# A change to a kernel

A Trainium2 kernel in raw Bass. Each change is traced through the code before it is run; then its result is given, and at the end why.

## The inputs

The reference program's inputs, by name, type and shape:

~~~text
x: float32 [2708, 512]
adj: int32 [2708, 2708]
L0_gnn_w_self: float32 [512, 512]
L0_gnn_w_neigh: float32 [512, 512]
L1_gnn_W_self: float32 [512, 512]
L1_gnn_b_self: float32 [512]
L1_gnn_W_nb: float32 [512, 512]
L1_gnn_b_nb: float32 [512]
L1_gnn_W_comb: float32 [1024, 512]
L1_gnn_b_comb: float32 [512]
L2_gnn_W_nb: float32 [512, 512]
L2_gnn_b_nb: float32 [512]
L2_gnn_W_line: float32 [512, 512]
L2_gnn_b_line: float32 [512]
L3_gnn_W: float32 [8, 512, 64]
L3_gnn_a1: float32 [8, 64]
L3_gnn_a2: float32 [8, 64]
~~~

## The kernel

This version passes the check below. Parts that the changes do not touch are left out, as marked.

~~~python
import concourse.bass as bass
from concourse import mybir
from contextlib import ExitStack
DT = mybir.dt
ALU = mybir.AluOpType
ACT = mybir.ActivationFunctionType
AX = mybir.AxisListType
RMAX = bass.bass_isa.ReduceOp.max
P = 128
N = 2708
D = 512
NT = (N + P - 1) // P
NP = NT * P
TAIL = N - (NT - 1) * P
KT = D // P
H, O = 8, 64
OC = O + 1
MC = 96
PB = D // MC
NB = (NT + PB - 1) // PB
KEEP = 64
EPS = 1e-5
H_SCALE = 2.0 ** 11
W_SCALE = 2.0 ** 8
Y_SCALE = 2.0 ** 8
UNSCALE = 1.0 / (H_SCALE * W_SCALE)
EDGE = 2.0
def pipeline(eng, stages, period=2, begin=None, until=None):
    high, low = max(l for l, _ in stages), min(l for l, _ in stages)
    first, last = period - low, NT - 2 - high
    turns = max(0, (last - first + 1) // period)
    def step(u, base):
        for lead, fn in stages:
            if isinstance(u, int):
                if 0 <= u + lead < NT:
                    fn(u + lead, (u + lead) % period)
            else:
                fn(u + lead, (base + lead) % period)
    for u in range(-high if begin is None else begin, first if until is None else until):
        step(u, u)
    if until is not None:
        return
    if turns > 0:
        with eng.Fori(first, first + (turns - 1) * period + 1, period) as u:
            for k in range(period):
                step(u + k, first + k)
    for u in range(first + turns * period, NT - low):
        step(u, u)
def inner(t, least):
    return not isinstance(t, int) or t >= least
def gnn_program(nc, x_in, adj, w_self0, w_neigh0, w_self1, b_self1, w_nb1, b_nb1, w_comb, b_comb,
                w_nb2, b_nb2, w_line2, b_line2, w3, a1, a2, out):
    ctx = ExitStack()
    with ctx:
        f32, f16, bf16, u8, i32 = DT.float32, DT.float16, DT.bfloat16, DT.uint8, DT.int32
        def sb(name, shape, dt):
            return ctx.enter_context(nc.sbuf_tensor(name, shape, dt))
        sems = {}
        def S(name):
            if name not in sems:
                sems[name] = ctx.enter_context(nc.semaphore(name))
            return sems[name]
        w_parts = nc.dram_tensor("w_parts", [5, P, 2 * KT * D], f16).ap()
        self_rows = nc.dram_tensor("self_rows", [NT, P, D], f32).ap()
        h0_row = nc.dram_tensor("h0_row", [NT, P], f32).ap()
        ratio_rows = nc.dram_tensor("ratio_rows", [H * NT, P], f32).ap()
        ratio_flat = ratio_rows.rearrange("a b -> (a b)")
        V = sb("neigh_code", [P, NT, NP], u8)
        X = sb("residual", [P, NT, D], f32)
        Yr = sb("products", [P, NT * H * OC + MC - OC], f32)
        Z = sb("arena", [P, 14080], f32)
        SMALL = sb("small", [P, 416], f32)
        def carve(region, byte, shape, dt):
            size = {f32: 4, i32: 4, f16: 2, bf16: 2, u8: 1}[dt]
            count = 1
            for n in shape:
                count *= n
            v = region[:, byte // 4: byte // 4 + (count * size + 3) // 4].bitcast(dt)
            if len(shape) == 1:
                return v
            names = "abcd"[:len(shape)]
            return v.rearrange(f"p ({' '.join(names)}) -> p {' '.join(names)}", **dict(zip(names[1:], shape[1:])))
# ... lines 83 to 85 left out
        Y = Yr[:, 0:NT * D].bitcast(f16).rearrange("p (t s n) -> p t s n", s=2, n=D)
# ... lines 87 to 127 left out
        wh_sum = tmpb
        raw = carve(Xf, 0, [5, KT, D], f32)
        a12 = carve(Xf, 40960, [2, D], f32)
        wc = carve(Vf, 0, [2, KT, D], f32)
# ... lines 132 to 145 left out
        has = carve(SMALL, 440, [NT], f32)
# ... lines 147 to 154 left out
        before = carve(SMALL, 1048, [NT + P], bf16)
        tri = carve(SMALL, 1348, [P], bf16)
        PS = ctx.enter_context(nc.psum_tensor("PS", [P, 8, D], f32))
# ... lines 158 to 164 left out
        def everyone(eng, k):
            eng.drain().then_inc(S("phase"), 1)
            eng.wait_ge(S("phase"), 4 * k)
        SPLITS = [(0, 0, 0), (1, 1, 1), (2, 3, 2), (3, 4, 0), (4, 5, 0)]
        MATRIX = [m for _, m, _ in SPLITS]
        MATS = {1: [1, 3], 2: [4, 5], 3: [2]}
        def parts_of(m):
            return Wt[:, 0] if m == 0 else parts[m % 2]
        def rows(k):
            return P if k < NT - 1 else TAIL
        def parity_count(t, s):
            return 8 * (t - s) + 16
        def adj_count(t, s4):
            return 4 * (t - s4) + 16
        def unit(h2, hh, jt):
            return (2 * h2 + hh) * NT + jt
        def head_col(region, h2, hh, jt):
            return region[:, :, :].rearrange("p h t -> p (h t)")[:, bass.ds(unit(h2, hh, jt), 1)]
        def wh_tile(h2, hh, jt):
            return Yr[:, bass.ds(unit(h2, hh, jt) * OC, MC)]
        def heads(eng, work, before=None, extra={}):
            def head(h2, hh):
                n = 2 * h2 + hh
# ... lines 188 to 200 left out
            head(0, 1)
            with eng.Fori(1, H // 2, 1) as h2:
                head(h2, 0)
                head(h2, 1)
            for jt in sorted(extra):
                extra[jt](H - 1)
        def project_dve(dve, l, part="all"):
            b0 = NT * l
            if l >= 2:
                dve.wait_ge(S("g_x"), NT * (l - 2) + 4 if part == "first tiles" else NT * (l - 1))
            def rows_of(t, s):
                return x_stage[:, s, :] if l == 0 else X[:, t, :]
            def add_sums(t, s4):
                dve.wait_ge(S(f"xr{s4}"), adj_count(t, s4))
                dve.scalar_tensor_tensor(tmpa[:, :], biasA[:, :], s_col[:, bass.ds(t, 1)], own0[:, t, :],
                                         ALU.mult, ALU.add).then_inc(S("p_t0"), 1)
            def add_relu(t, s4):
                dve.wait_ge(S("p_t0"), t + 1)
                dve.scalar_tensor_tensor(X[:, t, :], tmpa[:, :], 0.0, X[:, t, :], ALU.max, ALU.add)\
                    .then_inc(S("p_x1"), 1)
            def statistics(t, s4):
                if l == 0:
                    dve.wait_ge(S(f"x{s4}"), adj_count(t, s4))
                if l == 1:
                    dve.wait_ge(S("p_x1"), t + 1)
                dve.memset(spare[:, 0:1], 0.0)
                dve.bn_stats(st6[:, s4 % 2, :], rows_of(t, s4)).then_inc(S("p_st"), 1)
            def variance(t, s4):
                s = s4 % 2
                dve.wait_ge(S("p_st"), b0 + t + 1)
                dve.memset(spare[:, 1:2], 0.0)
                dve.bn_aggr(mv[:, s, :], st6[:, s, :]).then_inc(S("p_mv"), 1)
            def add_eps(t, s4):
                s = s4 % 2
                dve.wait_ge(S("p_mv"), b0 + t + 1)
                dve.tensor_scalar_add(veps[:, s, :], mv[:, s, 1:2], EPS).then_inc(S("p_var"), 1)
            def invert(t, s4):
                s = s4 % 2
                dve.wait_ge(S("p_sd"), b0 + t + 1)
                dve.reciprocal(rs[:, s, :], sd[:, s, :]).then_inc(S("p_rs"), 1)
            def normalise_rows(t, s4):
                s = s4 % 2
                dve.wait_ge(S("p_rs"), b0 + t + 1)
                dve.tensor_scalar(xn[:, s, :], rows_of(t, s4), mv[:, s, 0:1], rs[:, s, :], ALU.subtract, ALU.mult)\
                    .then_inc(S("p_xn"), 1)
                if l == 0:
                    dve.wait_ge(S("p_xn"), t + 1)
                    dve.tensor_scalar(h0col[:, bass.ds(t, 1)], xn[:, s, 0:1], 0.0, 1.0 / H_SCALE, ALU.max, ALU.mult)\
                        .then_inc(S("p_h0"), 1)
            def low_part(t, s4):
                s = s4 % 2
                dve.wait_ge(S("p_hi"), b0 + t + 1)
                if inner(t, 2):
                    dve.wait_ge(S("p_tr"), b0 + t - 1)
                dve.scalar_tensor_tensor(h_lo[:, s, :], xn[:, s, :], 0.0, h_hi[:, s, :], ALU.max, ALU.subtract)\
                    .then_inc(S("p_lo"), 1)
            def results(t, s4):
                s = s4 % 2
                if l in (1, 2) and isinstance(t, int) and t == NT - 1:
                    aggregate_dve(dve, l, "first tiles")
                if l < 3:
                    dve.wait_ge(S("p_mm"), b0 + t + 1)
                if l == 1:
                    if inner(t, 2):
                        dve.wait_ge(S(f"own_out{s}"), parity_count(t, s) - 16)
                    dve.scalar_tensor_tensor(stage[:, s, :], PS[:, 2 + s, :], UNSCALE, biasB[:, :],
                                             ALU.mult, ALU.add).then_inc(S("p_own"), 1)
                if l == 2:
                    if inner(t, 1):
                        dve.wait_ge(S("p_q3"), t)
                    dve.scalar_tensor_tensor(tmpa[:, :], PS[:, 2 + s, :], UNSCALE, biasA[:, :],
                                             ALU.mult, ALU.add).then_inc(S("p_q1"), 1)
                    dve.wait_ge(S("p_q1"), t + 1)
                    dve.scalar_tensor_tensor(tmpb[:, :], tmpa[:, :], 0.01, tmpa[:, :], ALU.mult, ALU.max)\
                        .then_inc(S("p_q2"), 1)
                    dve.wait_ge(S("p_q2"), t + 1)
                    dve.tensor_tensor(X[:, t, :], X[:, t, :], tmpb[:, :], ALU.add).then_inc(S("p_q3"), 1)
                if l == 3:
                    dve.wait_ge(S("p_f"), 2 * t + 2)
                    r = rows(t) if isinstance(t, int) else P
                    if inner(t, 1):
                        dve.wait_ge(S("wh_sum"), t)
                    total = wh_sum.rearrange("p (h o) -> p h o", o=O)
                    dve.tensor_tensor(total[0:r], Wh[0:r, :, t, 0:O], total[0:r], ALU.add).then_inc(S("wh_sum"), 1)
                    return
                dve.wait_ge(S("p_yhi"), b0 - NT + t + 1)
                dve.scalar_tensor_tensor(Y[:, t, 1, :], PS[:, 4 + s, :], Y_SCALE * UNSCALE, Y[:, t, 0, :],
                                         ALU.mult, ALU.subtract).then_inc(S("p_free"), 1)
            if l == 1:
                stages = [(4, add_sums), (3, invert), (4, add_relu), (3, normalise_rows), (4, statistics),
                          (2, low_part), (4, variance), (4, add_eps)]
            else:
                stages = [(4, statistics), (3, invert), (4, variance), (3, normalise_rows), (4, add_eps), (2, low_part)]
            if l > 0:
                stages.append((-2 if l == 3 else -1, results))
            if part == "first tiles":
                pipeline(dve, stages, until=0)
            else:
                pipeline(dve, stages, period=4 if l < 2 else 2, begin=0 if part == "rest" else None)
        def project_act(act, l):
            b0 = NT * l
            def deviation(t, s):
                act.wait_ge(S("p_var"), b0 + t + 1)
                act.activation(sd[:, s, :], veps[:, s, :], ACT.Sqrt, scale=1.0 / H_SCALE ** 2).then_inc(S("p_sd"), 1)
            def high_part(t, s):
                act.wait_ge(S("p_xn"), b0 + t + 1)
                if inner(t, 2):
                    act.wait_ge(S("p_tr"), b0 + t - 1)
                act.activation(h_hi[:, s, :], xn[:, s, :], ACT.Relu).then_inc(S("p_hi"), 1)
            def transposed(t, s):
                act.wait_ge(S("p_tr"), b0 + t + 1)
                if inner(t, 2):
                    act.wait_ge(S("p_mm"), b0 + t - 1)
                act.activation(hT[:, s].rearrange("p a b -> p (a b)"), PS[:, s, :].bitcast(f16), ACT.Copy)\
                    .then_inc(S("p_hT"), 1)
            def results(t, s):
                act.wait_ge(S("p_mm"), b0 + t + 1)
                if l == 0:
                    act.activation(own0[:, t, :], PS[:, 2 + s, :], ACT.Copy, scale=UNSCALE).then_inc(S("p_free"), 1)
                elif l < 3:
                    act.activation(Y[:, t, 0, :], PS[:, 4 + s, :], ACT.Copy, scale=Y_SCALE * UNSCALE)\
                        .then_inc(S("p_yhi"), 1)
                else:
                    act.activation(Wh[:, :, t, 0:O], PS[:, 2 + s, :].rearrange("p (h o) -> p h o", o=O), ACT.Copy,
                                   scale=UNSCALE).then_inc(S("p_f"), 1)
                    act.activation(f1[:, :, bass.ds(t, 1)], PS[:, 4 + s, 0:H].unsqueeze(2), ACT.Copy,
                                   scale=UNSCALE).then_inc(S("p_f"), 1)
                    act.activation(f2[:, :, bass.ds(t, 1)], PS[:, 4 + s, H:2 * H].unsqueeze(2), ACT.Copy,
                                   scale=UNSCALE).then_inc(S("p_free"), 1)
            pipeline(act, [(-1, results), (1, transposed), (4, deviation), (3, high_part)])
        def project_pe(pe, l):
            b0 = NT * l
            if l == 0:
                pe.wait_ge(S("w_lo"), 1)
            else:
                pe.wait_ge(S("wt"), 16 * sum(len(MATS[k]) for k in range(1, l + 1)))
            if l == 3:
                pe.wait_ge(S("fw_lo"), 1)
            def turn(t, s):
                pe.wait_ge(S("p_lo"), b0 + t + 1)
                if inner(t, 2):
                    pe.wait_ge(S("p_hT"), b0 + t - 1)
                for part, h in enumerate((h_hi, h_lo)):
                    for k in range(KT):
                        c = part * KT + k
                        ins = pe.transpose(PS[:, s, :].bitcast(f16)[:, c * P:(c + 1) * P],
                                           h[:, s, k * P:(k + 1) * P], ident_h[:, :])
                ins.then_inc(S("p_tr"), 1)
            def products(t, s):
                pe.wait_ge(S("p_hT"), b0 + t + 1)
                if inner(t, 2):
                    pe.wait_ge(S("p_free"), b0 + t - 1)
                outs = [(PS[:, 2 + s, :], lambda part, k: Wt[:, 0, part, k, :])]
                if l in (1, 2):
                    outs.append((PS[:, 4 + s, :], lambda part, k: Wt[:, 1, part, k, :]))
                if l == 3:
                    outs.append((PS[:, 4 + s, 0:2 * H], lambda part, k: Fw[:, part, k, :]))
                for hpart, wparts in ((0, (0, 1)), (1, (0,))):
                    for k in range(KT):
                        for dst, w in outs:
                            for wpart in wparts:
                                ins = pe.matmul(dst, hT[:, s, hpart * KT + k, :], w(wpart, k),
                                                start=hpart == 0 and k == 0 and wpart == 0,
                                                stop=hpart == 1 and k == KT - 1)
                ins.then_inc(S("p_mm"), 1)
            pipeline(pe, [(1, turn), (0, products)])
        def aggregate_dve(dve, l, part="rest"):
            b0 = NT * (l - 1)
            def neighbours(t, s):
                if inner(t, 2):
                    dve.wait_ge(S("g_mm"), b0 + t - 1)
                dve.tensor_scalar(blk[:, s], V[:, :, bass.ts(t, P)], 2.0, None,
                                  ALU.is_ge if l == 1 else ALU.is_equal).then_inc(S("g_blk"), 1)
                if l == 2:
                    dve.tensor_scalar(V[:, :, bass.ts(t, P)], V[:, :, bass.ts(t, P)], 2.0, None, ALU.is_ge)\
                        .then_inc(S("g_v"), 1)
            def update(t, s):
                if isinstance(t, int) and t == NT - 2:
                    project_dve(dve, l + 1, "first tiles")
                dve.wait_ge(S("g_mm"), b0 + t + 1)
                if inner(t, 1):
                    dve.wait_ge(S("g_x"), b0 + t)
                if l == 1:
                    dve.wait_ge(S(f"own_in{s}"), parity_count(t, s))
                    dve.scalar_tensor_tensor(tmpa[:, :], PS[:, 6 + s, :], rdeg[:, bass.ds(t, 1)], stage[:, s, :],
                                             ALU.mult, ALU.add).then_inc(S("g_t1"), 1)
                    dve.wait_ge(S("g_t1"), b0 + t + 1)
                    dve.scalar_tensor_tensor(X[:, t, :], tmpa[:, :], 0.0, X[:, t, :], ALU.max, ALU.add)\
                        .then_inc(S("g_x"), 1)
                else:
                    dve.scalar_tensor_tensor(tmpa[:, :], PS[:, 6 + s, :], rcnt[:, bass.ds(t, 1)], biasC[:, :],
                                             ALU.mult, ALU.add).then_inc(S("g_t1"), 1)
                    dve.wait_ge(S("g_t1"), b0 + t + 1)
                    dve.scalar_tensor_tensor(tmpb[:, :], tmpa[:, :], 0.01, tmpa[:, :], ALU.mult, ALU.max)\
                        .then_inc(S("g_t2"), 1)
                    dve.wait_ge(S("g_t2"), t + 1)
                    dve.scalar_tensor_tensor(X[:, t, :], tmpb[:, :], has[:, bass.ds(t, 1)], X[:, t, :],
                                             ALU.mult, ALU.add).then_inc(S("g_x"), 1)
            if part == "first tiles":
                pipeline(dve, [(1, neighbours), (-1, update)], until=0)
                return
            if l == 2:
                dve.wait_ge(S("p_q3"), NT)
            pipeline(dve, [(1, neighbours), (-1, update)], begin=0)
        def aggregate_pe(pe, l):
            b0 = NT * (l - 1)
            pe.wait_ge(S("p_free"), NT * (l + 1))
            def aggregate(t, s):
                pe.wait_ge(S("g_blk"), b0 + t + 1)
                if inner(t, 2):
                    pe.wait_ge(S("g_t1"), b0 + t - 1)
                for j in range(NT):
                    for part in range(2):
                        ins = pe.matmul(PS[:, 6 + s, :], blk[:, s, j, :], Y[:, j, part, :],
                                        start=j == 0 and part == 0, stop=j == NT - 1 and part == 1)
                ins.then_inc(S("g_mm"), 1)
            pipeline(pe, [(0, aggregate)])
        by_rows = "(t p) k -> p t k"
        @block.sync
        def _(sp):
            sp.dma_start(raw[:, 0], w_self0.rearrange(by_rows, p=P)).then_inc(S("raw0"), 16)
            def load_x(t, s4):
                if inner(t, 4):
                    sp.wait_ge(S("p_xn"), t - 3)
                if isinstance(t, int) and t == NT - 1:
                    sp.dma_start(x_stage[0:TAIL, s4, :], x_in[t * P:N, :]).then_inc(S(f"x{s4}"), 16)
                else:
                    sp.dma_start(x_stage[:, s4, :], x_in[bass.ts(t, P), :]).then_inc(S(f"x{s4}"), 16)
            pipeline(sp, [(0, load_x)], period=4)
            sp.dma_start(raw[:, 1], w_self1.rearrange(by_rows, p=P)).then_inc(S("raw1"), 16)
            sp.dma_start(wc[:, 0], w_comb[0:D, :].rearrange(by_rows, p=P)).then_inc(S("wc0"), 16)
            with nc.allow_non_contiguous_dma(reason="biases as columns"):
                sp.dma_start(bcol[:, 0, :], b_self1.rearrange("(t p) -> p t", p=P)).then_inc(S("bcol"), 16)
                sp.dma_start(bcol[:, 1, :], b_nb1.rearrange("(t p) -> p t", p=P)).then_inc(S("bcol"), 16)
            sp.dma_start(raw[:, 2], w_nb1.rearrange(by_rows, p=P)).then_inc(S("raw2"), 16)
            sp.dma_start(wc[:, 1], w_comb[D:2 * D, :].rearrange(by_rows, p=P)).then_inc(S("wc1"), 16)
            sp.dma_start(biasB[:, :], b_comb.partition_broadcast(P)).then_inc(S("biasB"), 16)
            sp.dma_start(raw[:, 3], w_line2.rearrange(by_rows, p=P)).then_inc(S("raw3"), 16)
            sp.dma_start(raw[:, 4], w_nb2.rearrange(by_rows, p=P)).then_inc(S("raw4"), 16)
            sp.dma_start(a12[:, 0, :], a1.rearrange("h o -> (h o)").partition_broadcast(P)).then_inc(S("a12"), 16)
            sp.dma_start(a12[:, 1, :], a2.rearrange("h o -> (h o)").partition_broadcast(P)).then_inc(S("a12"), 16)
            sp.wait_ge(S("w_tr"), KT)
            sp.dma_start(raw[:, 0], w_neigh0.rearrange(by_rows, p=P)).then_inc(S("raw0"), 16)
            sp.wait_ge(S("h0_sb"), 1)
            sp.dma_start(h0_row[:, :], h0T[0:NT, :]).then_inc(S("h0_dram"), 16)
            sp.wait_ge(S("h0_dram"), 16)
            sp.dma_start(h0_all[:, :], h0_row.rearrange("a b -> (a b)").partition_broadcast(P)).then_inc(S("h0_all"), 16)
            sp.wait_ge(S("w_tr"), 2 * KT)
            for k in range(KT):
                sp.dma_start(raw[:, 1, k, :].rearrange("p (h o) -> p h o", o=O),
                             w3[:, k * P:(k + 1) * P, :].rearrange("h p o -> p h o")).then_inc(S("raw1"), 16)
            for m in (1, 2, 3):
                sp.wait_ge(S("w_lo"), m + 1)
                sp.dma_start(w_parts[m - 1], parts_of(m).rearrange("p a b c -> p (a b c)"))\
                  .then_inc(S(f"w_out{m % 2}"), 16)
            sp.wait_ge(S("fw32"), 1)
            sp.wait_ge(S("rcols"), 1)
            sp.wait_ge(S("w_tr"), 5 * KT)
            def load_adj(t, s):
                if inner(t, 4):
                    sp.wait_ge(S("b_mask"), t - 3)
                    sp.wait_ge(S("b_rowsum"), t - 3)
                    sp.wait_ge(S("b_s"), t - 3)
                if isinstance(t, int) and t == NT - 1:
                    sp.dma_start(adj_in[0:TAIL, s, :], adj[t * P:N, :]).then_inc(S(f"adj{s}"), 16)
                else:
                    sp.dma_start(adj_in[:, s, :], adj[bass.ts(t, P), :]).then_inc(S(f"adj{s}"), 16)
            pipeline(sp, [(0, load_adj)], period=4)
            sp.wait_ge(S("w_out0"), 32)
            sp.wait_ge(S("w_out1"), 48)
            def load_weights(layer):
                for n, m in enumerate(MATS[layer]):
                    sp.dma_start(Wt[:, n].rearrange("p a b c -> p (a b c)"), w_parts[m - 1]).then_inc(S("wt"), 16)
            sp.wait_ge(S("b_mask"), NT)
            sp.wait_ge(S("x_clear"), 1)
            def load_x1(t, s):
                if inner(t, 4):
                    sp.wait_ge(S("p_x1"), t - 3)
                if isinstance(t, int) and t == NT - 1:
                    sp.dma_start(X[0:TAIL, t, :], x_in[t * P:N, :]).then_inc(S(f"xr{s}"), 16)
                else:
                    sp.dma_start(X[:, t, :], x_in[bass.ts(t, P), :]).then_inc(S(f"xr{s}"), 16)
            def store_own(t, s4):
                s = s4 % 2
                sp.wait_ge(S("p_own"), t + 1)
                sp.dma_start(self_rows[t], stage[:, s, :]).then_inc(S(f"own_out{s}"), 16)
            pipeline(sp, [(6, load_x1), (-1, store_own)], period=4, until=-2)
            sp.wait_ge(S("phase"), 8)
            load_weights(1)
            pipeline(sp, [(6, load_x1), (-1, store_own)], period=4, begin=-2)
            for s in range(2):
                sp.wait_ge(S(f"own_out{s}"), 16 * (NT // 2))
            def load_own(t, s):
                if inner(t, 2):
                    sp.wait_ge(S("g_t1"), t - 1)
                sp.dma_start(stage[:, s, :], self_rows[t]).then_inc(S(f"own_in{s}"), 16)
            sp.wait_ge(S("p_mm"), 2 * NT)
            load_weights(2)
            sp.dma_start(biasA[:, :], b_line2.partition_broadcast(P)).then_inc(S("bias2"), 16)
            sp.dma_start(biasC[:, :], b_nb2.partition_broadcast(P)).then_inc(S("bias2"), 16)
            pipeline(sp, [(0, load_own)])
            sp.wait_ge(S("p_mm"), 3 * NT)
            load_weights(3)
            sp.wait_ge(S("r_sb"), 2)
            sp.dma_start(ratio_rows[0:P, :], rT[:, 0, :]).then_inc(S("r_dram"), 16)
            sp.dma_start(ratio_rows[P:H * NT, :], rT[0:H * NT - P, 1, :]).then_inc(S("r_dram"), 16)
            sp.wait_ge(S("r_dram"), 32)
            def load_ratio(h, first, last):
                sp.dma_start(ratio[h % 2][:, first:last], ratio_flat[h * NP + first:h * NP + last].partition_broadcast(P))\
                  .then_inc(S(f"ratio{h % 2}"), 16)
            load_ratio(0, 0, NP)
            sp.wait_ge(S("x_iso"), 1)
            load_ratio(1, 0, NP - D)
            sp.wait_ge(S("x_iso"), NT)
            load_ratio(1, NP - D, NP)
            for h in range(2, H):
                sp.wait_ge(S("l_relu"), NT * (h - 1))
                load_ratio(h, 0, NP)
            for first, last in ((0, H - 2), (H - 2, H)):
                cols = slice(first * O, last * O)
                sp.wait_ge(S("l_x"), last)
                sp.dma_start(out[0:(NT - 1) * P, cols].rearrange("(t p) c -> p t c", p=P), X[:, 0:NT - 1, cols])\
                  .then_inc(S("out"), 16)
                sp.dma_start(out[(NT - 1) * P:N, cols], X[0:TAIL, NT - 1, cols]).then_inc(S("out"), 16)
            sp.wait_ge(S("out"), 64)
        @block.gpsimd
        def _(pool):
            for m in (ident_f, ident_h, ident_b):
                pool.memset(m[:, :], 0.0).then_inc(S("zeroed"), 1)
            pool.wait_ge(S("zeroed"), 3)
            for m in (ident_f, ident_h, ident_b):
                pool.affine_select(out=m[:, :], in_=m[:, :], compare_op=ALU.not_equal, fill=1.0,
                                   base=0, pattern=[[-1, P]], channel_multiplier=1).then_inc(S("ident"), 1)
            pool.wait_ge(S("p_mm"), NT)
            pool.memset(mask[:, :, N:NP], 0.0).then_inc(S("cst0"), 1)
            pool.memset(before[:, 0:NT], 0.0).then_inc(S("cst0"), 1)
            pool.memset(before[:, NT:NT + P], 1.0 / EDGE).then_inc(S("cst0"), 1)
            pool.memset(tri[:, 0:P], 1.0 / EDGE).then_inc(S("cst0"), 1)
            pool.memset(pick[:, :, :], 0.0).then_inc(S("cst0"), 1)
            pool.wait_ge(S("cst0"), 5)
            pool.affine_select(out=tri[:, 0:P], in_=tri[:, 0:P], compare_op=ALU.is_ge, fill=0.0,
                               base=0, pattern=[[1, P]], channel_multiplier=-1).then_inc(S("cst"), 1)
            pool.affine_select(out=pick[:, :, :], in_=pick[:, :, :], compare_op=ALU.not_equal, fill=1.0,
                               base=0, pattern=[[-1, NT], [0, P]], channel_multiplier=1).then_inc(S("cst"), 1)
            everyone(pool, 1)
            everyone(pool, 2)
            pool.wait_ge(S("fmax"), 2)
            pool.partition_all_reduce(gmax[:, :, :].rearrange("p a b -> p (a b)"),
                                      fmax[:, :, :].rearrange("p a b -> p (a b)"), P, RMAX).then_inc(S("gmax"), 1)
            everyone(pool, 3)
        @block.scalar
        def _(act):
            def weight_act(job, m, product):
                for k in range(KT):
                    act.wait_ge(S("w_tr"), job * KT + k + 1)
                    if k == 0 and job >= 2:
                        act.wait_ge(S("w_lo"), MATRIX[job - 2] + 1)
                    act.activation(wT[:, job % 2, k, :], PS[:, k % 2, :], ACT.Copy).then_inc(S("w_ev"), 1)
                src = wT[:, job % 2]
                if product:
                    for k in range(KT):
                        act.wait_ge(S("w_mm"), (product - 1) * KT + k + 1)
                        if k == 0 and product == 2:
                            act.wait_ge(S("w_lo"), MATRIX[1] + 1)
                        act.activation(wP[:, k, :], PS[:, 2 + k % 2, :], ACT.Copy).then_inc(S("w_pev"), 1)
                    src = wP
                    act.wait_ge(S("w_pev"), product * KT)
                else:
                    act.wait_ge(S("w_ev"), (job + 1) * KT)
                if m >= 3:
                    act.wait_ge(S(f"w_out{m % 2}"), 16 * ((m - 1) // 2))
                act.activation(parts_of(m)[:, 0], src, ACT.Copy, scale=W_SCALE).then_inc(S("w_hi"), 1)
            weight_act(*SPLITS[0])
            project_act(act, 0)
            act.wait_ge(S("h0_ps"), 1)
            act.activation(h0T[0:NT, :], PS[0:NT, 0, 0:P], ACT.Copy).then_inc(S("h0_sb"), 1)
            weight_act(*SPLITS[1])
            act.wait_ge(S("raw1"), 16 + 16 * KT)
            act.activation(parts_of(2)[:, 0], raw[:, 1], ACT.Copy, scale=W_SCALE).then_inc(S("w_hi"), 1)
            for job in SPLITS[2:]:
                weight_act(*job)
            for m in (4, 5):
                act.wait_ge(S("w_lo"), m + 1)
                act.dma_start(w_parts[m - 1], parts_of(m).rearrange("p a b c -> p (a b c)"))\
                   .then_inc(S(f"w_out{m % 2}"), 16)
            act.wait_ge(S("wsum_ps"), 1)
            act.activation(biasA[:, :], PS[:, 6, :], ACT.Copy).then_inc(S("wsum"), 1)
            act.wait_ge(S("fw32"), 1)
            act.activation(Fw[:, 0], fw32[:, :, :], ACT.Copy, scale=W_SCALE).then_inc(S("fw_hi"), 1)
            everyone(act, 1)
            def row_sum(t, s4):
                act.wait_ge(S(f"adj{s4}"), adj_count(t, s4))
                if inner(t, 1):
                    act.wait_ge(S("b_rowsum"), t)
                act.activation(junk_s[:, 0:N], adj_in[:, s4, :], ACT.Copy,
                               accum_out=rowsum[:, bass.ds(t, 1)]).then_inc(S("b_rowsum"), 1)
            def mask_out(t, s4):
                s = s4 % 2
                for g in range(3):
                    n = min(8, NT - 8 * g)
                    act.wait_ge(S("b_tr"), 3 * t + g + 1)
                    if g == 0 and inner(t, 2):
                        act.wait_ge(S("b_code"), 3 * t - 3)
                    act.activation(maskT[:, s, 8 * g:8 * g + n, :].rearrange("p a b -> p (a b)"),
                                   PS[:, g, :].bitcast(bf16)[:, 0:n * P], ACT.Copy, scale=EDGE).then_inc(S("b_maskT"), 1)
            pipeline(act, [(2, row_sum), (1, mask_out)], period=4)
            everyone(act, 2)
            project_act(act, 1)
            project_act(act, 2)
            project_act(act, 3)
            act.wait_ge(S("args"), 1)
            act.activation(rexp[:, :, :], rexp[:, :, :], ACT.Exp).then_inc(S("exps"), 1)
            act.activation(b_exp[:, :, :], barg[:, :, :], ACT.Exp).then_inc(S("exps"), 1)
            act.activation(dexp[:, :, :], dexp[:, :, :], ACT.Exp).then_inc(S("exps"), 1)
            for k in range(2):
                n = P if k == 0 else H * NT - P
                act.wait_ge(S("r_ps"), k + 1)
                act.activation(rT[0:n, k, :], PS[0:n, k, 0:P], ACT.Copy).then_inc(S("r_sb"), 1)
            act.wait_ge(S("mean_lo"), 1)
            act.activation(mean_lo[:, :], mean_lo[:, :], ACT.Exp).then_inc(S("mean_exp"), 1)
            everyone(act, 3)
            def relu(h2, hh, jt, slot):
                back = 2 if hh == 0 and isinstance(jt, int) and jt < 2 else 3
                act.wait_ge(S("prob_free"), unit(h2, hh, jt) + 4 - back)
                act.activation(prob[slot][:, :], ratio[hh][:, :], ACT.Relu,
                               bias=head_col(d_neg, h2, hh, jt), scale=head_col(b_exp, h2, hh, jt)).then_inc(S("l_relu"), 1)
            def elu_exp(n):
                act.wait_ge(S("l_min"), n + 1)
                slab = Wh[:, n, :, 0:O]
                act.activation(slab, slab, ACT.Exp).then_inc(S("l_exp"), 1)
            heads(act, relu, extra={NT - 2: elu_exp},
                  before=lambda h2, hh: act.wait_ge(S(f"ratio{hh}"), 16 * h2 + 16 * (1 + hh)))
        @block.vector
        def _(dve):
            links = [0]
            def link(ins):
                links[0] += 1
                ins.then_inc(S("link"), 1)
                dve.wait_ge(S("link"), links[0])
            def low(m, src):
                dve.wait_ge(S("w_hi"), m + 1)
                dve.scalar_tensor_tensor(parts_of(m)[:, 1].rearrange("p a b -> p (a b)"), src.rearrange("p a b -> p (a b)"),
                                         W_SCALE, parts_of(m)[:, 0].rearrange("p a b -> p (a b)"),
                                         ALU.mult, ALU.subtract).then_inc(S("w_lo"), 1)
            low(0, wT[:, 0])
            project_dve(dve, 0)
            dve.wait_ge(S("bcol"), 32)
            dve.tensor_copy(bcols[:, :, :], bcol[:, 0, :].unsqueeze(2).to_broadcast([P, KT, P])).then_inc(S("bcols"), 1)
            dve.wait_ge(S("w_bias"), 1)
            dve.tensor_copy(bcols[:, :, :], bcol[:, 1, :].unsqueeze(2).to_broadcast([P, KT, P])).then_inc(S("bcols"), 1)
            low(1, wP)
            low(2, raw[:, 1])
            dve.wait_ge(S("a12"), 32)
            dve.wait_ge(S("raw1"), 16 + 16 * KT)
            for a in range(2):
                for k in range(KT):
                    link(dve.tensor_tensor(fw_tmp[:, :], raw[:, 1, k, :], a12[:, a, :], ALU.mult))
                    link(dve.tensor_reduce(fw32[:, k, a * H:(a + 1) * H],
                                           fw_tmp[:, :].rearrange("p (h o) -> p h o", o=O), AX.X, ALU.add))
            dve.sem_inc(S("fw32"), 1)
            dve.wait_ge(S("raw0"), 32)
            link(dve.tensor_reduce(rsum4[:, :], raw[:, 0], AX.X, ALU.add))
            dve.tensor_copy(rcols[:, :, :], rsum4[:, :].unsqueeze(2).to_broadcast([P, KT, P])).then_inc(S("rcols"), 1)
            low(3, wP)
            dve.wait_ge(S("w_bias"), 2)
            dve.wait_ge(S("biasB"), 16)
            dve.scalar_tensor_tensor(biasB[:, :], PS[:, 7, :], 1.0, biasB[:, :], ALU.mult, ALU.add).then_inc(S("bias1"), 1)
            low(4, wT[:, 1])
            low(5, wT[:, 0])
            dve.wait_ge(S("fw_hi"), 1)
            dve.scalar_tensor_tensor(Fw[:, 1], fw32[:, :, :], W_SCALE, Fw[:, 0], ALU.mult, ALU.subtract)\
                .then_inc(S("fw_lo"), 1)
            everyone(dve, 1)
            def neighbour_sum(t, s4):
                if inner(t, 1):
                    dve.wait_ge(S("b_s"), t)
                else:
                    dve.wait_ge(S("h0_all"), 16)
                dve.scalar_tensor_tensor(junk_v[:, 0:N], adj_in[:, s4, :], 1.0, h0_all[:, 0:N], ALU.mult, ALU.mult,
                                         accum_out=s_col[:, bass.ds(t, 1)]).then_inc(S("b_s"), 1)
            def make_mask(t, s4):
                s = s4 % 2
                dve.wait_ge(S(f"adj{s4}"), adj_count(t, s4))
                if inner(t, 2):
                    dve.wait_ge(S("b_tr"), 3 * t - 3)
                dve.tensor_scalar(mask[:, s, 0:N], adj_in[:, s4, :], 0.0, None, ALU.is_gt).then_inc(S("b_mask"), 1)
            def counts_out(t, s4):
                dve.wait_ge(S("b_count"), t + 1)
                dve.tensor_copy(deg[:, bass.ds(t, 1)], PS[:, 7, P:P + 1])
                dve.tensor_scalar_min(carry[:, s4 % 2, :], PS[:, 7, 0:P], KEEP + 1.0).then_inc(S("b_carry"), 1)
            def code_out(t, s4):
                s = s4 % 2
                if not inner(t, 1):
                    dve.wait_ge(S("w_out0"), 32)
                    dve.wait_ge(S("w_out1"), 48)
                for g in range(3):
                    n = min(8, NT - 8 * g)
                    b = 3 + 2 * ((s + g) % 2)
                    dve.wait_ge(S("b_cum"), 3 * t + g + 1)
                    dve.scalar_tensor_tensor(
                        V[:, 8 * g:8 * g + n, bass.ts(t, P)],
                        PSf[:, b * D:b * D + n * P].rearrange("p (a b) -> p a b", b=P),
                        KEEP + 0.5, maskT[:, s, 8 * g:8 * g + n, :], ALU.is_gt, ALU.add)\
                        .then_inc(S("b_code"), 1)
            pipeline(dve, [(0, counts_out), (2, make_mask), (0, code_out), (1, neighbour_sum)], period=4)
            dve.wait_ge(S("b_rowsum"), NT)
            dve.wait_ge(S("b_s"), NT)
            dve.memset(X[:, NT - 1, :], 0.0).then_inc(S("x_clear"), 1)
            dve.wait_ge(S("b_carry"), NT)
            link(dve.scalar_tensor_tensor(s_col[:, :], rowsum[:, :], 0.0, s_col[:, :], ALU.is_gt, ALU.mult))
            link(dve.tensor_scalar(rdeg[:, :], deg[:, :], 1.0, Y_SCALE, ALU.max, ALU.mult))
            link(dve.reciprocal(rdeg[:, :], rdeg[:, :]))
            link(dve.tensor_scalar(rcnt[:, :], deg[:, :], float(KEEP), 1.0, ALU.min, ALU.max))
            link(dve.tensor_scalar(rcnt[:, :], rcnt[:, :], Y_SCALE, None, ALU.mult))
            link(dve.reciprocal(rcnt[:, :], rcnt[:, :]))
            link(dve.tensor_scalar(has[:, :], deg[:, :], 0.0, None, ALU.is_gt))
            link(dve.tensor_scalar(iso[:, :], has[:, :], -1.0, 1.0, ALU.mult, ALU.add))
            everyone(dve, 2)
            project_dve(dve, 1)
            aggregate_dve(dve, 1)
            dve.wait_ge(S("bias2"), 32)
            project_dve(dve, 2, "rest")
            aggregate_dve(dve, 2)
            link(dve.memset(Wh[:, :, :, O:OC], 1.0))
            link(dve.memset(Yr[:, NT * H * OC:NT * H * OC + MC - OC], 0.0))
            link(dve.memset(wh_sum[:, :], 0.0))
            project_dve(dve, 3, "rest")
            dve.wait_ge(S("p_free"), 4 * NT)
            dve.memset(ones_f[:, :], 1.0).then_inc(S("ones"), 1)
            for k, f in enumerate((f1, f2)):
                dve.tensor_reduce(fmax[:, k, :], f[:, :, :], AX.X, ALU.max).then_inc(S("fmax"), 1)
            dve.wait_ge(S("gmax"), 1)
            link(dve.tensor_tensor(zmax[:, :], gmax[:, 0, :], gmax[:, 1, :], ALU.add))
            link(dve.tensor_scalar(guard[:, :], zmax[:, :], 0.8, 0.0, ALU.mult, ALU.max))
            link(dve.tensor_scalar(guard[:, :], guard[:, :], -1.0, 60.0, ALU.mult, ALU.add))
            link(dve.scalar_tensor_tensor(rbias[:, :], gmax[:, 1, :], 0.8, guard[:, :], ALU.mult, ALU.add))
            link(dve.scalar_tensor_tensor(rexp[:, :, :], f1[:, :, :], 0.8,
                                          rbias[:, :].unsqueeze(2).to_broadcast([P, H, NT]), ALU.mult, ALU.add))
            link(dve.tensor_tensor(barg[:, :, :], f2[:, :, :],
                                   gmax[:, 1, :].unsqueeze(2).to_broadcast([P, H, NT]), ALU.subtract))
            link(dve.scalar_tensor_tensor(dexp[:, :, :], barg[:, :, :], 0.2,
                                          guard[:, :].unsqueeze(2).to_broadcast([P, H, NT]), ALU.mult, ALU.add))
            dve.sem_inc(S("args"), 1)
            dve.wait_ge(S("exps"), 3)
            link(dve.tensor_scalar(d_neg[:, :, :], dexp[:, :, :], -1.0, None, ALU.mult))
            dve.wait_ge(S("mean_ps"), 1)
            dve.wait_ge(S("r_ps"), 2)
# ... lines 748 to 753 left out
            def masked(h2, hh, jt, slot):
                dve.wait_ge(S("l_relu"), unit(h2, hh, jt) + 1)
                dve.scalar_tensor_tensor(prob[slot][:, :], prob[slot][:, :], head_col(d_neg, h2, hh, jt),
                                         V[:, jt, :], ALU.subtract, ALU.mult).then_inc(S("l_prob"), 1)
                if isinstance(h2, int) and (h2, hh) == (0, 0):
                    dve.scalar_tensor_tensor(X[:, jt, :], mean_lo[:, :], iso[:, bass.ds(jt, 1)], X[:, jt, :],
                                             ALU.mult, ALU.add).then_inc(S("x_iso"), 1)
            def normalise(n):
                for b in range(NB):
# ... lines 763 to 765 left out
                    if b == 0:
                        dve.wait_ge(S("prob_free"), NT * (n + 1) + 3)
                        if inner(n, 1):
                            dve.wait_ge(S("l_norm"), NB * n)
                    dve.tensor_scalar(den.unsqueeze(2), sums[:, :, O:OC], 1e-37, None, ALU.max)\
                        .then_inc(S("l_den"), 1)
                    dve.wait_ge(S("l_den"), NB * n + b + 1)
# ... lines 773 to 776 left out
            def positive(n):
                dve.wait_ge(S("l_norm"), NB * (n + 1))
                if not inner(n, 1):
                    dve.wait_ge(S("x_iso"), NT)
                slab = Wh[:, n, :, 0:O]
                xh = X[:, :, bass.ts(n, O)]
                dve.scalar_tensor_tensor(xh, slab, 0.0, xh, ALU.max, ALU.add).then_inc(S("l_pos"), 1)
                dve.tensor_scalar(slab, slab, 0.0, None, ALU.min).then_inc(S("l_min"), 1)
            def finish(n):
                dve.wait_ge(S("l_exp"), n + 1)
                dve.wait_ge(S("l_pos"), n + 1)
                xh = X[:, :, bass.ts(n, O)]
                dve.scalar_tensor_tensor(xh, Wh[:, n, :, 0:O], -1.0, xh, ALU.add, ALU.add).then_inc(S("l_x"), 1)
            heads(dve, masked, extra={0: normalise, 2: positive, NT - 2: finish})
        @block.tensor
        def _(pe):
            pe.wait_ge(S("ident"), 3)
            def weight_pe(job, m, product):
                pe.wait_ge(S(f"raw{job}"), 16)
                for k in range(KT):
                    n = job * KT + k
                    if n >= 2:
                        pe.wait_ge(S("w_ev"), n - 1)
                    for o in range(KT):
                        ins = pe.transpose(PS[:, k % 2, o * P:(o + 1) * P], raw[:, job, o, k * P:(k + 1) * P],
                                           ident_f[:, :])
                    ins.then_inc(S("w_tr"), 1)
# ... lines 804 to 832 left out
            def mask_turn(t, s4):
                s = s4 % 2
                pe.wait_ge(S("b_mask"), t + 1)
                for g in range(3):
                    if inner(t, 1):
                        pe.wait_ge(S("b_maskT"), 3 * t - 2 + g)
                    for c in range(min(8, NT - 8 * g)):
                        j = 8 * g + c
                        ins = pe.transpose(PS[:, g, :].bitcast(bf16)[:, c * P:(c + 1) * P],
                                           mask[:, s, j * P:(j + 1) * P], ident_b[:, :])
                    ins.then_inc(S("b_tr"), 1)
            def tile_counts(t, s4):
                s = s4 % 2
                pe.wait_ge(S("b_maskT"), 3 * t + 3)
                if inner(t, 1):
                    pe.wait_ge(S("b_carry"), t)
                for j in range(NT):
                    pe.matmul(PS[:, 7, 0:P], before[:, NT - 1 - j:NT - 1 - j + P], maskT[:, s, j, :],
                              start=j == 0, stop=j == NT - 1)
                for j in range(NT):
                    ins = pe.matmul(PS[:, 7, P:P + 1], maskT[:, s, j, :], before[:, NT:NT + 1],
                                    start=j == 0, stop=j == NT - 1)
                ins.then_inc(S("b_count"), 1)
            def running(t, s4):
                s = s4 % 2
                pe.wait_ge(S("b_carry"), t + 1)
                for g in range(3):
# ... lines 860 to 871 left out
                    ins.then_inc(S("b_cum"), 1)
            pipeline(pe, [(1, mask_turn), (0, tile_counts), (0, running)], period=4)
            everyone(pe, 2)
            project_pe(pe, 1)
# ... lines 876 to 888 left out
            def attend(h2, hh, jt, slot):
                pe.wait_ge(S("l_prob"), unit(h2, hh, jt) + 1)
                for i in range(NT):
                    b, c = i // PB, (i % PB) * MC
                    first = isinstance(jt, int) and jt == 0 and c == 0
                    if first and (not isinstance(h2, int) or 2 * h2 + hh >= 1):
                        pe.wait_ge(S("l_norm"), NB * (2 * h2 + hh - 1) + b + 1)
                    ins = pe.matmul(PS[:, b, c:c + MC], prob[slot][:, i * P:(i + 1) * P], wh_tile(h2, hh, jt),
                                    start=first, stop=False, skip_group_check=True)
                ins.then_inc(S("prob_free"), 1)
            heads(pe, attend)
_INS = ["x", "adj", "L0_gnn_w_self", "L0_gnn_w_neigh", "L1_gnn_W_self", "L1_gnn_b_self", "L1_gnn_W_nb",
        "L1_gnn_b_nb", "L1_gnn_W_comb", "L1_gnn_b_comb", "L2_gnn_W_nb", "L2_gnn_b_nb", "L2_gnn_W_line",
        "L2_gnn_b_line", "L3_gnn_W", "L3_gnn_a1", "L3_gnn_a2"]
def kernel(**inputs):
# ... lines 904 to 908 left out
    for name in _INS:
        a = np.ascontiguousarray(inputs[name])
        arrays[f"in_{name}"] = a
        args.append(nc.dram_tensor(f"in_{name}", a.shape, mybir.dt.from_np(a.dtype), kind="ExternalInput").ap())
    args.append(nc.dram_tensor("out_x", (N, D), mybir.dt.float32, kind="ExternalOutput").ap())
# ... lines 914 to 917 left out
~~~

## The check

Each version is built for the chip and then run in the instruction-level simulator with its race detector on. The run must end, and the outputs must be finite and agree with the reference within bounds. A version can fail by a data race, a semaphore race, a deadlock, NaN or inf, wrong values, a read of memory that it has not written, or a refusal by the build. The simulator fills memory that was never written with NaN and refuses most reads of bytes that still belong to an earlier tile.

## Change 1, to the kernel above

~~~diff
--- before.py
+++ after.py
@@ -418,7 +418,6 @@
         by_rows = "(t p) k -> p t k"
         @block.sync
         def _(sp):
-            sp.dma_start(raw[:, 0], w_self0.rearrange(by_rows, p=P)).then_inc(S("raw0"), 16)
             def load_x(t, s4):
                 if inner(t, 4):
                     sp.wait_ge(S("p_xn"), t - 3)
@@ -426,7 +425,9 @@
                     sp.dma_start(x_stage[0:TAIL, s4, :], x_in[t * P:N, :]).then_inc(S(f"x{s4}"), 16)
                 else:
                     sp.dma_start(x_stage[:, s4, :], x_in[bass.ts(t, P), :]).then_inc(S(f"x{s4}"), 16)
-            pipeline(sp, [(0, load_x)], period=4)
+            pipeline(sp, [(0, load_x)], period=4, until=1)
+            sp.dma_start(raw[:, 0], w_self0.rearrange(by_rows, p=P)).then_inc(S("raw0"), 16)
+            pipeline(sp, [(0, load_x)], period=4, begin=1)
             sp.dma_start(raw[:, 1], w_self1.rearrange(by_rows, p=P)).then_inc(S("raw1"), 16)
             sp.dma_start(wc[:, 0], w_comb[0:D, :].rearrange(by_rows, p=P)).then_inc(S("wc0"), 16)
             with nc.allow_non_contiguous_dma(reason="biases as columns"):
@@ -642,8 +643,9 @@
                 dve.scalar_tensor_tensor(parts_of(m)[:, 1].rearrange("p a b -> p (a b)"), src.rearrange("p a b -> p (a b)"),
                                          W_SCALE, parts_of(m)[:, 0].rearrange("p a b -> p (a b)"),
                                          ALU.mult, ALU.subtract).then_inc(S("w_lo"), 1)
+            project_dve(dve, 0, "first tiles")
             low(0, wT[:, 0])
-            project_dve(dve, 0)
+            project_dve(dve, 0, "rest")
             dve.wait_ge(S("bcol"), 32)
             dve.tensor_copy(bcols[:, :, :], bcol[:, 0, :].unsqueeze(2).to_broadcast([P, KT, P])).then_inc(S("bcols"), 1)
             dve.wait_ge(S("w_bias"), 1)
~~~

### Trace

1. Hunks, in order.
 - Sync: the load `raw[:, 0]` <- `w_self0` (`raw0` +16) is removed from the front.
 - Sync: `load_x` is split at `until=1` / `begin=1`, with the `raw[:, 0]` load between the parts. This touches `x_stage` slots 0..3, `x0`..`x3` and `raw0`.
 - Vector: `project_dve(dve, 0, "first tiles")` now precedes `low(0, wT[:, 0])`, and `"rest"` follows it. This touches `x_stage`, `st6`, `mv`, `veps`, `rs`, `xn`, `h_lo`, `p_*` and `w_lo`.

2. Are all loads still issued once? The first call runs `range(0, 1)`, which is tile 0. The second runs u=1..3, since `first = period - low = 4`, and then the same Fori and tail up to 21. Tile t uses slot t % 4. Every tile is loaded once, `raw0` still gets its first 16 before the later `w_neigh0` load, and `weight_pe` still waits `raw0 >= 16`. The sync split closes.

3. Does moving `low(0)` later block another engine? The Vector engine's first part spans u=-4..-1. Its last needs are `invert(2)`, `p_sd >= 3`, and `low_part(1)`, `p_hi >= 2`.
 - ScalarE's `weight_act(*SPLITS[0])` has no product and waits only on `w_tr` and `w_ev`. It then runs `deviation(0..2)` and `high_part(0..1)` in u=-4..-2.
 - Only at u=-1 does ScalarE's `transposed(0)` wait on `p_tr`, which PE gives after `w_lo >= 1`. By then the Vector engine can finish u=-1 and reach `low(0)`.
 - No cycle among these three.

4. Which slots does the first part use? The branch is `pipeline(dve, stages, until=0)`, with no period, so `period=2`. The other branch has `period=4 if l < 2 else 2`. In the base, "first tiles" is called only from `aggregate_dve` with l+1 = 2 or 3, where `rows_of` reads `X[:, t, :]` and `s4` picks only parity. Here l=0, and `rows_of` returns `x_stage[:, s, :]` indexed by `s4`.
 - u=-4: `statistics(0, 0)`, wait `x0 >= 16`. Right.
 - u=-3: `statistics(1, 1)`, wait `x1 >= 16`, and `normalise_rows(0)` slot (-3+3)%2 = 0. Right; `p_xn` = 1.
 - u=-2: `statistics(2, 0)`, since (-2+4)%2 = 0. The wait is `adj_count(2, 0)` = 4*2+16 = 24 on `x0`, then it reads `x_stage[:, 0]`. Tile 2 was loaded to slot 2 under `x2`.
 - u=-1: `statistics(3, 1)`, wait `x1 >= 24`, reads slot 1; `normalise_rows(2, 0)` reads slot 0.

5. Can 24 be reached, or is this a hang? Tile 0 brings `x0` to 16. Tile 4's load to slot 0 waits `p_xn >= 1`, met at u=-3, and takes it to 32. Tile 5 waits `p_xn >= 2`, met by `normalise_rows(1)` at u=-2, and takes `x1` to 32. Neither wait hangs.

6. What does the read after 24 meet? The Trainium skill's DMA page says that each engine adds to the semaphore as its own data lands, and only the full count means all data landed. A value of 24 is half of tile 4's increment, so `bn_stats` may read slot 0 while tile 4's DMA still writes it. Were the 16 delivered at once, the read would be ordered but would take tile 4's rows for tile 2: finite wrong statistics.

7. The hand-over to "rest", `begin=0`, period 4. u=0: `statistics(4, 0)` waits `x0 >= 32`, and `invert(3)` follows. Then `normalise_rows(3, 3)` reads `x_stage[:, 3]`, waiting only `p_rs >= 4`. Who ordered tile 3's DMA, which signals `x3`? `statistics(3, ...)` waited on `x1`. The first `x3` wait is `statistics(7, 3)` at u=3. ScalarE and PE do not wait on `x3`, nor does sync for this tile.

8. Does the issue order of tile 3 before tiles 4 and 5 order its write? The same skill page states that completion is not FIFO per issuing engine. Thus issue order alone does not order tile 3's write into slot 3 before this read, and no wait on `x3` does.

9. Remaining slots: `mv`, `st6`, `rs`, `xn`, `h_lo` use `s4 % 2`, and period 2 gives the same parity as 4. Semaphore counts `p_st`, `p_mv`, `p_var` continue with t, so the split duplicates or loses nothing.

10. Weighing: it is certain that the slot 3 read in `normalise_rows(3)` has no wait on `x3` before it, and the half-count read of slot 0 at 24 comes even earlier. Tiles 2 and 3 would also get wrong statistics, but outputs are compared only after the run. The expected first failure is a data race on `x_stage`, with wrong values behind it.

Verdict before the run: it fails with a data race (chance of passing: 2 in 100).

### Result

The version failed with a semaphore race.

~~~text
SemaphoreRace: DVE (I-1757) waits for semaphore $100 x0 >= 24, which can be met part-way through SP (I-71) (incremented it to 32): on hardware the wait may pass before all of it has landed.
~~~

## Trying a fix

Steps 4 and 6 found this: DVE I-1757, waiting for `x0` >= 24, is `statistics(2, 0)`, and SP I-71, reaching 32, is tile 4's load. The repair must give layer 0's first part the four-slot period, which also mends tile 3 on `x1` and `normalise_rows`.

~~~diff
--- before.py
+++ after.py
@@ -295,5 +295,5 @@
                 stages.append((-2 if l == 3 else -1, results))
             if part == "first tiles":
-                pipeline(dve, stages, until=0)
+                pipeline(dve, stages, period=4 if l < 2 else 2, until=0)
             else:
                 pipeline(dve, stages, period=4 if l < 2 else 2, begin=0 if part == "rest" else None)
~~~

Tiles 2 and 3 now wait for `x2` >= 16 and `x3` >= 16 and read slots 2 and 3. The turns -4 to -1 followed by `begin=0` give the original order, and layers 2 and 3 keep period 2. The wait order of ScalarE, PE and DVE closes without a cycle. The remaining risk is left-out carving: `xn`, `h_lo` or a statistics buffer might share bytes with `wT[:, 0]` before `low(0)` reads it. That seems unlikely. Chance of passing: 84 in 100.

The patched version passed the check.

The run confirms that period 4 in layer 0's first part clears the check; the patched version was not run on a chip. The patch cures the fault and gives up nothing of the change: the first turns still come before `low(0)` and the weight load still follows tile 0. The forecast's worry about shared bytes was a guess at left-out lines, and the pass speaks against it. The hunks were run only together.

## Why change 1 failed

The rule is the one in the message: a wait must not be met part-way through a DMA's increment. The Trainium skill's DMA page gives the reason: only the full count shows that all data landed.

Before the change, the only call for layer 0 took the branch with `period=4 if l < 2 else 2`, so each slot met its own semaphore at a whole count.

A chip would be harmed: the wait can pass on a half-landed tile, and the rows read are not tile 2's.

The trace in hindsight. Step 10 went wrong, in ranking. Step 6 had the half increment, and step 10 even said that this read "comes even earlier", yet it put the slot 3 read first. It assumed without checking that the partial wait shows up as a data race on `x_stage`. Steps 4 and 5 already show that no whole increment gives 24: `x0` goes 16, then 32. So the wait itself is unsound on every schedule, and it stands at u=-2, ahead of the `bn_stats` read behind it and of `normalise_rows(3, 3)` at u=0. The check reports such a wait as a semaphore race, a class of its own.

The second fault, in steps 4 and 7, holds on the code: tile 3 waited on `x1`, and its statistics read slot 1. No run showed it, as the check stopped earlier. The patched version does not have it, because `statistics(3, 3)` waits for `x3` >= 16.

To carry over. When a pipelined helper is called through a branch that no earlier caller used at this layer, recompute slot, semaphore and wait value for each prologue tile. A wait whose value falls inside a DMA's increment of 16 is a semaphore race, whatever is read after it, unless something before the wait already orders that whole increment.
